# A change to a kernel

A Trainium2 kernel in raw Bass. Each change is traced through the code before it is run; then its result is given, and at the end why.

## The inputs

From the reference program:

~~~python
kernel_name = 'mk_macaron_d1_jaxref_r8_2dbc9f'
~~~

The reference program's inputs, by name, type and shape:

~~~text
L0_attn_q: float32 [2, 512, 512]
L0_attn_w_qkv: float32 [6144, 512]
L0_attn_w_dense: float32 [512, 4096]
L0_ffn_gate_w: float32 [16, 512]
L0_ffn_w_gate_up: float32 [16, 256, 512]
L0_ffn_w_down: float32 [16, 512, 128]
L0_ffn_shared_w_gate_up: float32 [1024, 512]
L0_ffn_shared_w_down: float32 [512, 512]
~~~

## The kernel

This version passes the check below. Parts that the changes do not touch are left out, as marked.

~~~python
from contextlib import ExitStack
from collections import namedtuple
import concourse.bass as bass
from concourse import mybir
F32 = mybir.dt.float32
F32R = mybir.dt.float32r
U32 = mybir.dt.uint32
I32 = mybir.dt.int32
ALU = mybir.AluOpType
ACT = mybir.ActivationFunctionType
AX_X = mybir.AxisListType.X
P = 128
BATCH, SEQ, HID = 2, 512, 512
TOK = BATCH * SEQ
TT = TOK // P
HC = HID // P
NEXP, INTER = 16, 128
NSH = 4
HALF = TT // BATCH
SLOTS = NSH * BATCH
BEFORE = 4
TILES = (2 * TOK + NEXP * (P - 1)) // P
WORDS = TILES // 4 + 1
FIRST_BANKS = range(0, 2)
LAST_BANKS = range(2, 4)
EARLY_TILES = 9
LOADED_HALF = NEXP // 2 * 16
LOADED_ALL = NEXP * 16
ROUNDED = 12582912.0
DOWN_ORDER = (0, 1, 2, 3, 4, 6, 5, 7)
DOWN_AT = {s: DOWN_ORDER.index(s) for s in DOWN_ORDER}
RING = 4
GU = HC * 2 * INTER
FRONT = 2 * INTER
FW = GU + HID
WGU_AT = 20 * GU
HELD_BACK = WGU_AT // FW
KV, G, D = 8, 4, 128
ST = SEQ // P
SCORE_SCALE = float(D) ** -0.5
MASKED = -1.0e30
EPS = 1e-5
TRI = [P * i * (i + 1) // 2 for i in range(ST + 1)]
COL = [0, 512, 896, 1152]
PARTS = ((0, 0), (0, 1), (1, 0))
PRODUCTS = ("a11", "s2", "s3", "a22", "a12", "s1", "s4")
WEIGHT = {"a11": "b11", "s2": "t2", "s3": "t3", "a22": "t4", "a12": "b21", "s1": "t1", "s4": "b22"}
BLOCK = {"a11": (0, 0), "s2": (0, 1), "s3": (1, 1), "a22": (1, 0), "a12": (0, 0), "s1": (1, 1), "s4": (0, 1)}
FRESH = ("a11", "a12", "s1")
NP = len(PRODUCTS)
LEFT = ("a11", "a12", "a22", "s2", "s1", "s3", "s4")
RIGHT = ("b11", "t2", "t3", "t1", "t4", "b21", "b22")
SUMS = ("s3", "s1", "s2", "s4")
DONE = (-8, -7, -5, -3, -1, 0, 2, 4)
LAST = ("a11", "a12", "s2", "s1", "s3", "s4", "a22")
AHEAD_TILES = (2, 3)
LAST_BANK = {"a11": 3, "s2": 3, "s3": 3, "a22": 3, "a12": 2, "s1": 5, "s4": 5}
def build(nc, x_in, ffn_w, gate_w, wq, wkv, wd, out):
    keep = ExitStack()
    with keep:
        def sb(name, shape, dt, stack=keep):
            return stack.enter_context(nc.sbuf_tensor(name, shape, dt))
        def pair(name, shape, stack=keep):
            return [sb(f"{name}_hi", shape, F32R, stack), sb(f"{name}_lo", shape, F32R, stack)]
        def sem(name):
            return keep.enter_context(nc.semaphore(name))
        def sems(prefix, names):
            return namedtuple("Sems", names)(*[sem(f"{prefix}_{n}") for n in names.split()])
        bank = [keep.enter_context(nc.psum_tensor(f"bank{i}", [P, 512], F32)) for i in range(8)]
# ... lines 70 to 85 left out
        earlier = sb("earlier", [P, NEXP, NEXP], F32)
# ... lines 87 to 133 left out
        with ExitStack() as st:
# ... lines 135 to 152 left out
            def left_block(i, parities):
                block = pair(f"left0_{i}_{len(parities)}{parities[0]}", [P, 2 * P], st)
                for b in parities:
                    left0[b][i] = block
            for i in ("a22", "s3"):
                left_block(i, (0, 1))
            for i in ("a12", "s1", "s4"):
                left_block(i, (0,))
            for i in ("a11", "s2"):
                left_block(i, (0, 1))
            left_block("a12", (1,))
            vT = sb("vT", [P, SEQ], F32, st)
            vv = [pair(f"vv{b}", [P, ST - 1, D], st) for b in range(2)]
# ... lines 166 to 180 left out
        x_rows = nc.dram_tensor("x_rows", [TILES * P, HID], F32).ap()
        y_rows = nc.dram_tensor("y_rows", [TILES * P, HID], F32).ap()
        loaded = sems("loaded", "x0 x1 x2 x3 gate q kv d")
        consts = sems("consts", "mem ident below earlier counts fold ranks zero causal0 causal")
        NORMS = 3
# ... lines 186 to 199 left out
        att = sems("att", "w_hi w_lo proj_mm proj_hi proj_out s_mm masked exp inv normed t_mm t_hi t_lo "
                          "pv_mm o_mm added v_first left_hi left_lo left_sum right_hi right_lo right_sum")
        stored = sem("stored")
        def wait(eng, s, value):
            if isinstance(value, int) and value <= 0:
                return
            eng.wait_ge(s, value)
# ... lines 207 to 209 left out
        def ab_of(s):
            return ab[0 if s == SLOTS - 1 else s % 2]
        def gate_weights(e):
            return wgu_odd if e % 2 else wgu
        def down_weights(e):
            return wdn_late if e == NSH - 1 else wdn
        def norm_bank(n, t):
            if n == 1:
                return t
            return 1 if (n, t) == (2, 1) else 4 + t % 4
        def copies(n, k, count):
            return 16 * (n * len(range(k, TILES, RING)) + count)
        def places(eng, it, loads=False):
            word = eng.value_load(tile_w[0:1, bass.ds(it, 1)], min_val=0, max_val=NEXP ** (RING + 2) - 1)
            at = [(word >> 4 * k & NEXP - 1) * FW for k in range(RING + 2)]
            if not loads:
                return at, None
            late = [(word >> 4 * (k - 1) if k else word << 4) & LOADED_HALF for k in range(RING + 2)]
            return at, [e + LOADED_HALF for e in late]
        def tile_steps(step):
            for j in range(TILES + 1):
                step(j // RING, j % RING)
        def next_word(it, k):
            return k == RING - 1 and it < TILES // RING
        def exists(s, first, last):
            return first <= s <= last if isinstance(s, int) else True
        def att_slots(eng, slot):
            for k in range(8):
                slot(0, k)
            with eng.Fori(1, KV - 1) as g:
                for k in range(8):
                    slot(g, k)
            for k in range(8 + 1):
                slot(KV - 1, k)
        def att_tail(slot, first, last):
            for k in range(8 + first, 8 + last + 1):
                slot(KV - 1, k)
        UNITS = KV * BATCH * G
        def products(g, k):
            u = 8 * g + k
            if isinstance(u, int) and u > UNITS:
# ... lines 251 to 253 left out
                return []
            if not exists(u, 5, UNITS):
                return []
            first = 2 * ((k - 5) % 4)
# ... lines 258 to 260 left out
        def quad_of(g, k):
            return 2 * g + (k - 5) // 4
        def left(i, head_pair, b):
            return left1[i] if head_pair else left0[b][i]
        def last_read(i, g, k, head_pair):
            quad = 2 * g + (k - 1) // 4
            b = (k - 1) // 4 % 2
            back = 1 if head_pair or left0[0][i] is left0[1][i] else 2
            return NP * (quad - back) + PRODUCTS.index(i) + 1
        def evacuated(g, k):
            quad, r = 2 * g + k // 4, k % 4
            if r == 0:
                return att.left_lo, 2 * NP * (quad - 1) + NP + 1
            if r == 1:
                return att.left_sum, 2 * len(SUMS) * quad
            if r == 2:
                return att.left_lo, 2 * NP * quad + 1
            return att.left_sum, 2 * len(SUMS) * quad + len(SUMS)
        PROJ_AHEAD = 4
        QPOS = (0, 1, 3, 5)
        def qpos(u, r, among=QPOS):
            return r if isinstance(u, int) and u >= UNITS - G else among[r]
        XPOS = (None, 2, 4, 6)
        def first_cuts(cut, first=0, last=2 + G):
            flat = "p c d -> p (c d)"
            for n, (w, raw) in enumerate([(wks, raw_kv[:, 0]), (wvs, raw_kv[:, 1])]
                                         + [(wqs[r], raw_q[:, r]) for r in range(G)]):
                if first <= n < last:
                    cut(w[0][:].rearrange(flat), w[1][:].rearrange(flat), raw.rearrange(flat), n + 1)
        def cuts(g, k, cut):
            flat = "p c d -> p (c d)"
            base = 6 + 6 * g
            if exists(8 * g + k, 0, UNITS - 9):
                if k == 3:
                    cut(wks[0][:].rearrange(flat), wks[1][:].rearrange(flat), raw_kv[:, 0].rearrange(flat), base + 1)
                    cut(wvs[0][:].rearrange(flat), wvs[1][:].rearrange(flat), raw_kv[:, 1].rearrange(flat), base + 2)
                if 4 <= k <= 7:
                    r = k - 4
                    cut(wqs[r][0][:].rearrange(flat), wqs[r][1][:].rearrange(flat), raw_q[:, r].rearrange(flat),
                        base + 3 + r)
# ... lines 301 to 303 left out
            def load_x(pair_at):
                s = (loaded.x0, loaded.x1, loaded.x2, loaded.x3)[pair_at]
                part = slice(2 * pair_at, 2 * pair_at + 2)
                sp.dma_start(x[:, part, :], xv[:, part, :]).then_inc(s, 16)
            def load_shared(n, e):
                f = ffn[n]
                if e >= 2:
                    sp.wait_ge(f.dn_hi, e - 1)
                    sp.wait_ge(f.dn_lo, e - 1)
                sp.dma_start(raw_w[e % 2][:], ffn_w[NEXP + e]).then_inc(raw_loaded[e % 2], 16)
            def load_tile(n, it, k):
                j = 4 * it + k
                wait(sp, moe[n].x_mm, j - RING + 1)
                sp.dma_start(xn[:, k, :], x_rows[bass.ds(j * P, P), :]).then_inc(tile_in[k], 16)
            def store_tile(n, it, k):
                j = 4 * it + k
                sp.wait_ge(moe[n].y_out, j + 1)
                sp.dma_start(y_rows[bass.ds(j * P, P), :], xn[:, RING + k, :]).then_inc(tile_out[k], 16)
# ... lines 322 to 340 left out
                def load_expert(e):
                    if e == HELD_BACK:
                        sp.wait_ge(ffn[n].u_mm, 4)
                    sp.dma_start(experts[:, e * FW:(e + 1) * FW], ffn_w[e]).then_inc(moe[n].weights, 16)
                def first_half_there():
                    sp.wait_ge(moe[n].weights, LOADED_HALF)
                def some(*experts_at):
                    if n == 0:
                        for e in experts_at:
                            load_expert(e)
# ... lines 351 to 440 left out
            def low_gu(n, e):
                pool.wait_ge(ffn[n].gu_hi, e + 1)
                w = gate_weights(e)
                nc.gpsimd.tensor_tensor(w[1][:].rearrange("p c k i -> p (c k i)"), raw_w[e % 2][:, 0:GU],
                                        w[0][:].bitcast(F32).rearrange("p c k i -> p (c k i)"),
                                        ALU.subtract).then_inc(ffn[n].gu_lo, 1)
            def low_dn(n, e):
                pool.wait_ge(ffn[n].dn_hi, e + 1)
                nc.gpsimd.tensor_tensor(wdn[1][:], raw_w[e % 2][:, GU:FW], wdn[0][:].bitcast(F32),
                                        ALU.subtract).then_inc(ffn[n].dn_lo, 1)
            def routed(n):
                base = n * TILES
                def back(par, at, count):
                    pool.wait_ge(tile_part.back_hi, base + count)
                    nc.gpsimd.tensor_tensor(tback[par][1][:], experts[:, bass.ds(at + FRONT, GU - FRONT)],
                                            tback[par][0][:].bitcast(F32),
                                            ALU.subtract).then_inc(tile_part.back_lo, 1)
                def step(it, k):
                    nonlocal at
                    j, par = 4 * it + k, k % 2
                    if j <= TILES - 2:
                        back(1 - par, at[k + 2], j + 2)
                    if next_word(it, k):
                        at, _ = places(pool, it + 1)
# ... lines 465 to 507 left out
                def low(i):
                    n = RIGHT.index(i)
                    pool.wait_ge(att.right_hi, NP * g + n + 1)
                    if i in ("t1", "t2", "t3", "t4"):
                        pool.wait_ge(att.right_sum, 4 * g + ("t1", "t3", "t2", "t4").index(i) + 1)
                    nc.gpsimd.tensor_tensor(right[i][1][:], raw_b[i], right[i][0][:].bitcast(F32),
                                            ALU.subtract).then_inc(att.right_lo, 1)
                def combined(i, a, b):
                    nc.gpsimd.tensor_tensor(raw_b[i], raw_b[a], raw_b[b], ALU.subtract).then_inc(att.right_sum, 1)
# ... lines 517 to 533 left out
            def low_part(hi, lo, raw, count):
                wait(pool, att.w_hi, count)
                nc.gpsimd.tensor_tensor(lo, raw, hi.bitcast(F32), ALU.subtract).then_inc(att.w_lo, 1)
# ... lines 537 to 546 left out
        def _(act):
            def roots(n, h):
                act.wait_ge(norm[n].var, 2 * h + 1 if n == 2 else h + 1)
                part = slice(HALF * h, HALF * h + HALF)
                nc.scalar.activation(root[:, part], rvar[:, part], ACT.Sqrt).then_inc(norm[n].root, 1)
            def scaled(n, h):
                act.wait_ge(norm[n].var, 2 * h + 2)
                for t in range(HALF * h, HALF * h + HALF):
                    nc.scalar.activation(xn[:, t, :], x[:, t, :], ACT.Identity, bias=newt[:, t:t + 1],
                                         scale=rstd[:, t:t + 1]).then_inc(norm[n].mul, 1)
            def turned_norm(n, h):
                for t in range(HALF * h, HALF * h + HALF):
                    act.wait_ge(norm[n].transposed, t + 1)
                    nc.scalar.activation(xnT[0][:, :, t * P:(t + 1) * P],
                                         bank[norm_bank(n, t)][:].rearrange("p (c t) -> p c t", c=HC),
                                         ACT.Copy).then_inc(norm[n].hi, 1)
            def router(n):
                for b in range(BATCH):
                    act.wait_ge(route[n].logits, b + 1)
                    nc.scalar.activation(logT[b], bank[1 + 2 * b][0:2 * NEXP, :],
                                         ACT.Copy).then_inc(route[n].out, 1)
            def weigh(n):
                act.wait_ge(route[n].sub, 1)
                nc.scalar.activation(ratio[:], below_top[:], ACT.Exp).then_inc(route[n].exp, 1)
            def cut_gu(n, e):
                f = ffn[n]
                act.wait_ge(raw_loaded[e % 2], 16 * (n * NSH // 2 + e // 2 + 1))
                wait(act, f.u_mm, 2 * (e - 1))
                if e == NSH - 1:
                    act.wait_ge(moe[n].y_mm, TILES)
                nc.scalar.activation(gate_weights(e)[0][:].rearrange("p c k i -> p (c k i)"), raw_w[e % 2][:, 0:GU],
                                     ACT.Copy).then_inc(f.gu_hi, 1)
            def cut_dn(n, e):
                f = ffn[n]
                if e < NSH - 1:
                    wait(act, f.d_mm, 4 * 2 * e)
                nc.scalar.activation(down_weights(e)[0][:], raw_w[e % 2][:, GU:FW], ACT.Copy).then_inc(f.dn_hi, 1)
            def gate(n, s):
                f = ffn[n]
                act.wait_ge(f.g_mm, s + 1)
                wait(act, f.act_lo, s - 1)
                if s == 1:
                    act.wait_ge(route[n].turned, 1)
                nc.scalar.activation(sg[s % 2][:], bank[s % 2][:], ACT.Silu).then_inc(f.silu, 1)
            def high(n, s):
                f = ffn[n]
                act.wait_ge(f.mul, s + 1)
                wait(act, f.d_mm, 4 * (s - 1))
                nc.scalar.activation(ab_of(s)[0][:], sg[s % 2][:], ACT.Copy).then_inc(f.act_hi, 1)
            def shared(n, first, last):
                for s in range(first, last):
                    if s % 2 and s // 2 + 1 < NSH:
                        cut_gu(n, s // 2 + 1)
                    gate(n, s)
                    if s == SLOTS - 3:
                        cut_dn(n, NSH - 1)
                    high(n, s)
                    if s == 2:
                        cut_dn(n, 1)
# ... lines 606 to 608 left out
                def turned(par, count):
                    act.wait_ge(m.x_mm, count)
                    nc.scalar.activation(xT[par][0][:].rearrange("p c t -> p (c t)"), bank[2 + par][:],
                                         ACT.Copy).then_inc(m.x_out, 1)
                def front(at):
                    nc.scalar.activation(tfront[0][:], experts[:, bass.ds(at, FRONT)],
                                         ACT.Copy).then_inc(tile_part.front_hi, 1)
                def back(par, at, there):
                    act.wait_ge(m.weights, there)
                    nc.scalar.activation(tback[par][0][:], experts[:, bass.ds(at + FRONT, GU - FRONT)],
                                         ACT.Copy).then_inc(tile_part.back_hi, 1)
# ... lines 620 to 648 left out
            def high_part(hi, lo, raw, count):
                nc.scalar.activation(hi, raw, ACT.Copy).then_inc(att.w_hi, 1)
            def attention():
                def high_parts(g, k):
                    u = 8 * g + k
                    if k == 3 and exists(u, 0, UNITS - 9):
                        act.wait_ge(loaded.kv, 16 * (g + 2))
                        act.wait_ge(att.proj_mm, PROJ_AHEAD + 7 * (2 * g) + XPOS[2] + 1)
                    if 4 <= k <= 7 and exists(u, 0, UNITS - 9):
                        act.wait_ge(loaded.q, 16 * (g + 2))
                        act.wait_ge(att.proj_mm, PROJ_AHEAD + 7 * (2 * g + (k - 1) // 4) + QPOS[(k - 1) % 4] + 1)
                    for i in {2: ("b11",), 3: ("t2", "t3"), 4: ("t1",), 5: ("t4", "b21"), 6: ("b22",)}.get(k, ()):
                        right_hi(g, i)
                    cuts(g, k, high_part)
                def right_hi(g, i):
                    if i == "b11":
                        act.wait_ge(loaded.d, 16 * (g + 1))
                    if i in ("t1", "t2", "t3", "t4"):
                        act.wait_ge(att.right_sum, 4 * g + ("t1", "t3", "t2", "t4").index(i) + 1)
                    used = {w: n for n, w in enumerate(WEIGHT[p] for p in PRODUCTS)}[i]
                    wait(act, att.o_mm, NP * (2 * g - 1) + used + 1)
                    nc.scalar.activation(right[i][0][:], raw_b[i], ACT.Copy).then_inc(att.right_hi, 1)
                def left_hi(g, k, i, src):
                    head_pair, b = ((k - 1) // 2) % 2, (k - 1) // 4 % 2
                    quad = 2 * g + (k - 1) // 4
                    if i in SUMS:
                        act.wait_ge(att.left_sum, len(SUMS) * (2 * quad + head_pair) + SUMS.index(i) + 1)
                    wait(act, att.o_mm, last_read(i, g, k, head_pair))
                    nc.scalar.activation(left(i, head_pair, b)[0][:], src, ACT.Copy).then_inc(att.left_hi, 1)
                def heads(g, k):
                    u = 8 * g + k
                    act.wait_ge(att.pv_mm, u)
                    if k % 2:
                        wait(act, att.left_lo, NP * (4 * g + k // 2))
                        nc.scalar.activation(first_o[:], bank[1][:], ACT.Copy)
                        left_hi(g, k, "a11", bank[1][:, 0:2 * P])
                    else:
                        left_hi(g, k, "a12", bank[1][:, 0:2 * P])
                        left_hi(g, k, "a22", bank[1][:, 2 * P:])
                        left_hi(g, k, "s2", first_o[:, 0:2 * P])
                        left_hi(g, k, "s1", first_o[:, 2 * P:])
                        left_hi(g, k, "s3", o_diff[:])
                def turned_hi(u, n, lo_col, hi_col, b):
                    act.wait_ge(att.t_mm, 3 * u + n + 1)
                    if n == 0:
                        wait(act, att.pv_mm, u)
                    if n == 2:
                        nc.scalar.activation(pT_last[:], bank[b][:, hi_col - lo_col:hi_col - lo_col + P], ACT.Copy)
                    nc.scalar.activation(pT[0][:, lo_col:hi_col], bank[b][:, 0:hi_col - lo_col],
                                         ACT.Copy).then_inc(att.t_hi, 1)
                def query(src):
                    nc.scalar.activation(q_first[:], src[:, 0:P], ACT.Copy)
                    nc.scalar.activation(qT[0][:, P:], src[:, P:], ACT.Copy).then_inc(att.proj_hi, 1)
                def key(b):
                    nc.scalar.activation(k_first[b][:], bank[0][:, 0:P], ACT.Copy)
                    nc.scalar.activation(kT[b][0][:], bank[0][:], ACT.Copy).then_inc(att.proj_hi, 1)
                def value(b):
                    nc.scalar.activation(v_last[b][:], bank[0][:, 3 * P:], ACT.Copy)
                    nc.scalar.activation(vv[b][0][:, 0:3, :].rearrange("p c d -> p (c d)"), bank[0][:, 0:3 * P],
                                         ACT.Copy).then_inc(att.proj_hi, 1)
# ... lines 709 to 804 left out
        def _(dve):
# ... lines 806 to 810 left out
                def then(ins):
                    count[0] += 1
                    ins.then_inc(norm_chain, 1)
                    dve.wait_ge(norm_chain, count[0])
# ... lines 815 to 837 left out
            def statistics_ahead():
                dve.wait_ge(att.added, NP * (2 * KV - 1) - 1)
                for t in AHEAD_TILES:
                    nc.vector.bn_stats(stats[:, t, :], x[:, t, :]).then_inc(norm_chain, 1)
# ... lines 842 to 852 left out
                    return
                for t in range(HALF * h, HALF * h + HALF):
                    nc.vector.tensor_scalar(xn[:, t, :], x[:, t, :], mv[:, t, 0:1], rstd[:, t:t + 1], ALU.subtract,
                                            ALU.mult).then_inc(s.mul, 1)
            def normalise(n, h):
                scaled(n, h, statistics(n, h))
            def turned_norm(n, h, first=0, last=HALF):
                s = norm[n]
                for t in range(HALF * h + first, HALF * h + last):
                    dve.wait_ge(s.hi, t + 1)
                    nc.vector.tensor_tensor(xnT[1][:, :, t * P:(t + 1) * P],
                                            bank[norm_bank(n, t)][:].rearrange("p (c t) -> p c t", c=HC),
                                            xnT[0][:, :, t * P:(t + 1) * P].bitcast(F32),
                                            ALU.subtract).then_inc(s.lo, 1)
            def router(n):
                s = route[n]
                count = [0]
                def then(ins):
                    count[0] += 1
                    ins.then_inc(s.chain, 1)
                    dve.wait_ge(s.chain, count[0])
                logits = bank[7][:, 0:TT * NEXP].rearrange("p (t e) -> p t e", e=NEXP)
                dve.wait_ge(s.turned, 1)
                then(nc.vector.tensor_copy(scores[:], logits))
                for t in range(TT):
                    last = nc.vector.max(top8[:, t, :], scores[:, t, :])
                then(last)
                for t in range(TT):
                    last = nc.vector.max_index(idx8[:, t, :], top8[:, t, :], scores[:, t, :])
                then(last)
                then(nc.vector.tensor_copy(idxf[:], idx8[:]))
                dve.wait_ge(consts.counts, 1)
                for m in range(2):
                    then(nc.vector.tensor_tensor(hot[:, m], counts[:, 0:NEXP].unsqueeze(1).to_broadcast([P, TT, NEXP]),
                                                 idxf[:, :, m:m + 1].to_broadcast([P, TT, NEXP]), ALU.is_equal))
                nc.vector.tensor_tensor(chosen[:], hot[:, 0], hot[:, 1], ALU.add).then_inc(s.chosen, 1)
                nc.vector.tensor_tensor(below_top[:], top8[:, :, 1], top8[:, :, 0], ALU.subtract).then_inc(s.sub, 1)
                return then
            def place(n, then):
                s = route[n]
                rank = bank[2][:, 0:TT * NEXP].rearrange("p (t e) -> p t e", e=NEXP)
                total = bank[2][:, TT * NEXP:(TT + 1) * NEXP]
                dve.wait_ge(s.ranked, 1)
                then(nc.vector.tensor_scalar(ntile[:], total, 1.0 / P, (P - 1) / (2.0 * P), ALU.mult, ALU.add))
                then(nc.vector.tensor_scalar(ntile[:], ntile[:], ROUNDED, -ROUNDED, ALU.add, ALU.add))
                then(nc.vector.tensor_tensor(wide[:, 0:NEXP, :], earlier[:],
                                             ntile[:].unsqueeze(1).to_broadcast([P, NEXP, NEXP]), ALU.mult))
                then(nc.vector.tensor_reduce(ahead[:], wide[:, 0:NEXP, :], AX_X, ALU.add))
                nc.vector.tensor_tensor(upto[:], ahead[:], ntile[:], ALU.add)
                then(nc.vector.scalar_tensor_tensor(out=spot[:], in0=ahead[:].unsqueeze(1).to_broadcast([P, TT, NEXP]),
                                                    scalar=float(P), in1=rank, op0=ALU.mult, op1=ALU.add))
                then(nc.vector.tensor_tensor(hot[:], hot[:], spot[:].unsqueeze(1).to_broadcast([P, 2, TT, NEXP]),
                                             ALU.mult))
                then(nc.vector.tensor_reduce(rowf[:], hot[:], AX_X, ALU.add))
                nc.vector.tensor_copy(rows[:].rearrange("p t m -> p m t"), rowf[:]).then_inc(s.rows, 1)
            def tabulate(n, then):
                s = route[n]
                then(nc.vector.tensor_tensor(wide[0:1], counts[0:1].unsqueeze(2).to_broadcast([1, TILES + 3, NEXP]),
                                             upto[0:1].unsqueeze(1).to_broadcast([1, TILES + 3, NEXP]), ALU.is_gt))
                then(nc.vector.tensor_reduce(tilef[:], wide[0:1], AX_X, ALU.add))
                then(nc.vector.tensor_scalar(tilef[:], tilef[:], float(NEXP - 1), None, ALU.min))
                span = RING * (WORDS - 1) + 1
                then(nc.vector.tensor_copy(wordf[:], tilef[:, 0:span:RING]))
                for m in range(1, RING + 2):
                    then(nc.vector.scalar_tensor_tensor(out=wordf[:], in0=tilef[:, m:m + span:RING],
                                                        scalar=float(NEXP ** m), in1=wordf[:], op0=ALU.mult,
                                                        op1=ALU.add))
                then(nc.vector.tensor_copy(tile_w[:], wordf[:]))
                dve.wait_ge(s.exp, 1)
                then(nc.vector.tensor_scalar(tsum[:], ratio[:], 2.0, 2.0, ALU.mult, ALU.add))
                then(nc.vector.reciprocal(wtop[:, :, 0], tsum[:]))
                nc.vector.tensor_tensor(wtop[:, :, 1], wtop[:, :, 0], ratio[:], ALU.mult).then_inc(s.table, 1)
            def low_gu(n, e):
                dve.wait_ge(ffn[n].gu_hi, e + 1)
                w = gate_weights(e)
                nc.vector.tensor_tensor(w[1][:].rearrange("p c k i -> p (c k i)"), raw_w[e % 2][:, 0:GU],
                                        w[0][:].bitcast(F32).rearrange("p c k i -> p (c k i)"),
                                        ALU.subtract).then_inc(ffn[n].gu_lo, 1)
            def low_dn(n, e):
                dve.wait_ge(ffn[n].dn_hi, e + 1)
                w = down_weights(e)
                nc.vector.tensor_tensor(w[1][:], raw_w[e % 2][:, GU:FW], w[0][:].bitcast(F32),
                                        ALU.subtract).then_inc(ffn[n].dn_lo, 1)
            def add_down(n, s, tiles=range(HALF)):
                f = ffn[n]
                for t in tiles:
                    tile = HALF * (s % 2) + t
                    dve.wait_ge(f.d_mm, HALF * DOWN_AT[s] + t + 1)
                    if s < BEFORE:
                        wait(dve, f.added, HALF * (s - 2) + t + 1)
                    else:
                        dve.wait_ge(moe[n].added, 8 * (s % 2) + 4 * (t // 2) + 3 + t % 2)
                    nc.vector.scalar_tensor_tensor(out=x[:, tile, :], in0=bank[4 + t][:], scalar=0.5,
                                                   in1=x[:, tile, :], op0=ALU.mult, op1=ALU.add).then_inc(f.added, 1)
            def multiply(n, s):
                f = ffn[n]
                dve.wait_ge(f.silu, s + 1)
                dve.wait_ge(f.u_mm, s + 1)
                nc.vector.tensor_tensor(sg[s % 2][:], sg[s % 2][:], bank[2 + s % 2][:], ALU.mult).then_inc(f.mul, 1)
            def low(n, s):
                f = ffn[n]
                dve.wait_ge(f.act_hi, s + 1)
                nc.vector.tensor_tensor(ab_of(s)[1][:], sg[s % 2][:], ab_of(s)[0][:].bitcast(F32),
                                        ALU.subtract).then_inc(f.act_lo, 1)
            def shared(n, first, last):
                for s in range(first, last):
                    if s == 1:
                        low_gu(n, 1)
                    if s % 2 and s != 1 and s // 2 + 1 < NSH:
                        low_gu(n, s // 2 + 1)
                    multiply(n, s)
                    low(n, s)
                    if s:
                        add_down(n, s - 1)
                    if s == 2:
                        low_dn(n, 1)
            def routed(n):
                m = moe[n]
                base = n * TILES
                def turned(par, count):
                    dve.wait_ge(m.x_out, count)
                    nc.vector.tensor_tensor(xT[par][1][:].rearrange("p c t -> p (c t)"), bank[2 + par][:],
                                            xT[par][0][:].bitcast(F32).rearrange("p c t -> p (c t)"),
                                            ALU.subtract).then_inc(tile_part.x_lo, 1)
                def front(at, count):
                    dve.wait_ge(tile_part.front_hi, base + count)
                    nc.vector.tensor_tensor(tfront[1][:], experts[:, bass.ds(at, FRONT)],
                                            tfront[0][:].bitcast(F32), ALU.subtract).then_inc(tile_part.front_lo, 1)
                def step(it, k):
                    nonlocal at
                    j, par = 4 * it + k, k % 2
                    if exists(j, 0, TILES - 2):
                        turned(1 - par, j + 2)
                        front(at[k + 2], j + 2)
                    if exists(j, 0, TILES - 1):
                        dve.wait_ge(m.silu, j + 1)
                        nc.vector.tensor_tensor(ht[:], ht[:], bank[par][:, INTER:2 * INTER],
                                                ALU.mult).then_inc(m.mul, 1)
                    if j == 0:
                        add_down(n, BEFORE - 1, LAST_BANKS)
                    if exists(j, 1, TILES):
                        dve.wait_ge(m.y_mm, j)
                        if exists(j, RING + 1, TILES):
                            dve.wait_ge(tile_out[(k - 1) % 4], copies(n, (k - 1) % 4, it + (k - 1) // 4))
                        nc.vector.tensor_copy(xn[:, RING + (k - 1) % 4, :], bank[6 + 1 - par][:]).then_inc(m.y_out, 1)
                    if next_word(it, k):
                        at, _ = places(dve, it + 1)
                dve.wait_ge(route[n].table, 1)
                at, _ = places(dve, 0)
                front(at[1], 1)
                turned(0, 1)
                add_down(n, BEFORE - 1, FIRST_BANKS)
                dve.wait_ge(route[n].scattered, 2 * TT * 16)
                tile_steps(step)
            def combine(n, t):
                for m in range(2):
                    for tile in (t, t + 1):
                        if m == 0:
                            dve.wait_ge(gathered[tile], 2 * 16 * (n + 1))
                            dve.wait_ge(ffn[n].added, HALF * BEFORE)
                        wait(dve, moe[n].added, 2 * t + 2 * m - 1 + tile - t)
                        nc.vector.scalar_tensor_tensor(out=x[:, tile, :], in0=yg[:, tile, m, :],
                                                       scalar=wtop[:, tile, m:m + 1], in1=x[:, tile, :],
                                                       op0=ALU.mult, op1=ALU.add).then_inc(moe[n].added, 1)
            def attention():
                def turned_lo(u, n, lo_col, hi_col, b):
                    dve.wait_ge(att.t_hi, 3 * u + n + 1)
                    nc.vector.tensor_tensor(pT[1][:, lo_col:hi_col], bank[b][:, 0:hi_col - lo_col],
                                            pT[0][:, lo_col:hi_col].bitcast(F32), ALU.subtract).then_inc(att.t_lo, 1)
                def low(dst, src, hi, s):
                    nc.vector.tensor_tensor(dst, src, hi.bitcast(F32), ALU.subtract).then_inc(s, 1)
                def add_product(product, b):
                    i, before, o_bank = product
                    half, c = BLOCK[i]
                    part = x[:, 4 * b + 2 * half:4 * b + 2 * half + 2, c * (HID // 2):(c + 1) * (HID // 2)]
                    dve.wait_ge(att.o_mm, before + 1)
                    if isinstance(before, int) and before >= NP * (2 * KV - 1):
                        for p in [p for p in LAST[:LAST.index(i)] if BLOCK[p] == BLOCK[i]][-1:]:
                            dve.wait_ge(att.added, NP * (2 * KV - 1) + LAST.index(p) + 1)
                    nc.vector.tensor_tensor(part, o_bank[:].rearrange("p (t c) -> p t c", t=2), part,
                                            ALU.add).then_inc(att.added, 1)
                def left_lo(g, k, i, src):
                    head_pair, b = ((k - 1) // 2) % 2, (k - 1) // 4 % 2
                    quad = 2 * g + (k - 1) // 4
                    dve.wait_ge(att.left_hi, NP * (2 * quad + head_pair) + LEFT.index(i) + 1)
                    if i in SUMS:
                        dve.wait_ge(att.left_sum, len(SUMS) * (2 * quad + head_pair) + SUMS.index(i) + 1)
                    block = left(i, head_pair, b)
                    nc.vector.tensor_tensor(block[1][:], src, block[0][:].bitcast(F32),
                                            ALU.subtract).then_inc(att.left_lo, 1)
                def left_sum(dst, a, z, op):
                    nc.vector.tensor_tensor(dst, a, z, op).then_inc(att.left_sum, 1)
                def heads(g, k):
                    u = 8 * g + k
                    dve.wait_ge(att.pv_mm, u)
                    if k % 2:
                        left_lo(g, k, "a11", bank[1][:, 0:2 * P])
                        return
                    first, second = first_o[:, 0:2 * P], first_o[:, 2 * P:]
                    done = len(SUMS) * (4 * g + k // 2 - 1)
                    dve.wait_ge(att.left_hi, NP * (4 * g + k // 2 - 1) + 1)
                    left_sum(o_diff[:], first, second, ALU.subtract)
                    dve.wait_ge(att.left_hi, NP * (4 * g + k // 2 - 1) + LEFT.index("a22") + 1)
                    left_sum(second, bank[1][:, 2 * P:], second, ALU.add)
                    left_lo(g, k, "a12", bank[1][:, 0:2 * P])
                    dve.wait_ge(att.left_sum, done + 2)
                    left_sum(first, second, first, ALU.subtract)
                    left_lo(g, k, "a22", bank[1][:, 2 * P:])
                norm_then = None
                def slot(g, k):
                    nonlocal norm_then
                    u, par, r, b = 8 * g + k, k % 2, k % 4, (k // 4) % 2
                    quad = 2 * g + k // 4
                    if exists(u, 0, UNITS - 1):
                        for n, (i, bk, c) in enumerate(((3, 3, 0), (2, 4, 0), (0, 4, 384), (1, 5, 0))):
                            if n != 2:
                                dve.wait_ge(att.s_mm, 3 * u + (0, 1, 1, 2)[n] + 1)
                                nc.vector.memset(idle[:, n:n + 1], 0.0)
                            w = P * (i + 1)
                            nc.vector.tensor_tensor_reduce(sp_[par][:, TRI[i]:TRI[i + 1]], bank[bk][:, c:c + w],
                                                           causal[:, 512 - w:512], -SCORE_SCALE, 3.0e38, ALU.add,
                                                           ALU.min, nmax[par][:, i:i + 1]).then_inc(att.masked, 1)
                    late = r in (1, 3) and exists(u, 3, UNITS + 1)
                    todo = products(g, k)
                    if isinstance(u, int) and u == UNITS:
                        add_product(todo[-1], b=0)
                        todo = products(g, k + 1)
                    if exists(u, 1, UNITS):
                        turned_lo(u - 1, 0, COL[0], COL[1], 6)
                        turned_lo(u - 1, 1, COL[1], COL[2], 7)
                    if r and todo and exists(u, 0, UNITS):
                        add_product(todo.pop(0), b=(k - 5) // 4 % 2)
                    if late:
                        left_lo(g, k - 1, "s2", first_o[:, 0:2 * P])
                        left_sum(first_o[:, 0:2 * P], bank[1][:, 0:2 * P], first_o[:, 0:2 * P], ALU.subtract)
                    if isinstance(u, int) and u == UNITS:
                        add_product(todo[0], b=1)
                        todo = []
                    if isinstance(u, int) and u > UNITS:
                        adds = {product[0]: product for product in todo}
                        left_lo(g, k - 1, "s1", first_o[:, 2 * P:])
                        scaled(2, 0, norm_then)
                        add_product(adds["a12"], b=1)
                        add_product(adds["s2"], b=1)
                        left_lo(g, k - 1, "s3", o_diff[:])
                        add_product(adds["s1"], b=1)
                        left_lo(g, k - 1, "s4", first_o[:, 0:2 * P])
                        turned_norm(2, 0, 0, 2)
                        add_product(adds["s3"], b=1)
                        turned_norm(2, 0, 2, HALF)
                        add_product(adds["s4"], b=1)
                        norm_then = statistics(2, 1, lambda: add_product(adds["a22"], b=1))
                        return
                    if exists(u, 0, UNITS - 1):
                        dve.wait_ge(att.exp, 4 * u + 4)
                        nc.vector.reciprocal(pinv[par][:], psumr[par][:]).then_inc(att.inv, 1)
                    if exists(u, 1, UNITS):
                        turned_lo(u - 1, 2, COL[2], COL[3], 6)
                    if isinstance(u, int) and u == 0:
                        dve.wait_ge(att.proj_hi, 4)
                        low(qT[1][:, P:], bank[2][:, P:], qT[0][:, P:], att.proj_out)
                        dve.wait_ge(att.proj_hi, 5)
                        low(kT[1][1][:], bank[0][:], kT[1][0][:], att.proj_out)
                    elif exists(u, 0, UNITS - 2):
                        turns = 2 if isinstance(u, int) and u == 1 else qpos(u, r, (0, 1, 3, 4))
                        dve.wait_ge(att.proj_hi, 3 + 6 * quad + turns + 1)
                        low(qT[1][:, P:], bank[0][:, P:], qT[0][:, P:], att.proj_out)
                    if isinstance(u, int) and u == UNITS - 1:
                        add_product(todo.pop(0), b=0)
                    if late:
                        left_lo(g, k - 1, "s1", first_o[:, 2 * P:])
                        left_lo(g, k - 1, "s3", o_diff[:])
                        left_lo(g, k - 1, "s4", first_o[:, 0:2 * P])
                    for product in todo:
                        add_product(product, b=(k - 5) // 4 % 2)
                    if isinstance(u, int) and u == UNITS - 1:
                        statistics_ahead()
                    if isinstance(u, int) and u == UNITS:
                        norm_then = statistics(2, 0, lambda: heads(g, k))
                    elif exists(u, 1, UNITS):
                        heads(g, k)
                    if exists(u, 2, UNITS - 5):
                        if r == 1:
                            dve.wait_ge(att.proj_hi, 3 + 6 * quad + 2 + 1)
                            low(kT[1 - b][1][:], bank[0][:], kT[1 - b][0][:], att.proj_out)
                        if r == 2:
                            dve.wait_ge(att.proj_mm, PROJ_AHEAD + 7 * quad + XPOS[2] + 1)
                            nc.vector.tensor_copy(vT[:], bank[0][:]).then_inc(att.proj_out, 1)
                        if r == 3:
                            dve.wait_ge(att.proj_hi, 3 + 6 * quad + 5 + 1)
                            low(vv[1 - b][1][:, 0:3, :].rearrange("p c d -> p (c d)"), bank[0][:, 0:3 * P],
                                vv[1 - b][0][:, 0:3, :].rearrange("p c d -> p (c d)"), att.proj_out)
                dve.wait_ge(consts.causal, 1)
                dve.wait_ge(att.proj_hi, 1)
                low(kT[0][1][:], bank[0][:], kT[0][0][:], att.proj_out)
                then = statistics(1, 1)
                dve.wait_ge(att.proj_hi, 2)
                low(qT[1][:, P:], bank[1][:, P:], qT[0][:, P:], att.proj_out)
                scaled(1, 1, then)
                dve.wait_ge(att.proj_hi, 3)
                nc.vector.tensor_tensor(vv[0][1][:, 0:3, :].rearrange("p c d -> p (c d)"), bank[0][:, 0:3 * P],
                                        vv[0][0][:, 0:3, :].bitcast(F32).rearrange("p c d -> p (c d)"),
                                        ALU.subtract).then_inc(att.proj_out, 2)
                turned_norm(1, 1)
                att_slots(dve, slot)
                att_tail(slot, 1, 1)
                return norm_then
            def feed_forward(n, norm_then):
                if n == 0:
                    normalise(2 * n, 0)
                    turned_norm(2 * n, 0)
                    low_gu(n, 0)
                    normalise(2 * n, 1)
                else:
                    scaled(2 * n, 1, norm_then)
                if n == 0:
                    dve.wait_ge(once.gate_hi, 1)
                    nc.vector.tensor_tensor(gw[:, :, 1, :], gw_raw[:], gw[:, :, 0, :].bitcast(F32),
                                            ALU.subtract).then_inc(once.gate_lo, 1)
                turned_norm(2 * n, 1)
                low_dn(n, 0)
                shared(n, 0, 1)
                then = router(n)
                place(n, then)
                shared(n, 1, 2)
                tabulate(n, then)
                shared(n, 2, BEFORE)
                multiply(n, BEFORE)
                routed(n)
                low(n, BEFORE)
                low_gu(n, NSH - 1)
                multiply(n, BEFORE + 1)
                low(n, BEFORE + 1)
                dve.wait_ge(ffn[n].dn_lo, NSH - 1)
                low_dn(n, NSH - 1)
                combine(n, 0)
                multiply(n, SLOTS - 2)
                low(n, SLOTS - 2)
                combine(n, 2)
                add_down(n, SLOTS - 2)
            feed_forward(0, None)
            then = statistics(1, 0)
            multiply(0, SLOTS - 1)
            scaled(1, 0, then)
            low(0, SLOTS - 1)
            turned_norm(1, 0)
            combine(0, 4)
            combine(0, 6)
            add_down(0, SLOTS - 1)
            feed_forward(1, attention())
            multiply(1, SLOTS - 1)
            low(1, SLOTS - 1)
            combine(1, 4)
            combine(1, 6)
            add_down(1, SLOTS - 1)
        @block.tensor
        def _(pe):
            def turn_norm(n, h):
                if n == 0:
                    pe.wait_ge(consts.ident, 1)
                for t in range(HALF * h, HALF * h + HALF):
                    pe.wait_ge(norm[n].mul, t + 1)
                    if n != 1:
                        wait(pe, norm[n].lo, t - 3)
                    for c in range(HC):
                        last = nc.tensor.transpose(bank[norm_bank(n, t)][:, c * P:(c + 1) * P], xn[:, t, c * P:(c + 1) * P],
                                                   ident[:])
                    last.then_inc(norm[n].transposed, 1)
            def router(n):
                if n == 0:
                    pe.wait_ge(once.gate_lo, 1)
                    pe.wait_ge(consts.fold, 2)
                for b in range(BATCH):
                    pe.wait_ge(norm[2 * n].lo, HALF * (b + 1))
                    for c in range(HC):
                        nc.tensor.matmul(bank[1 + 2 * b][0:2 * NEXP, :], gw[:, c].rearrange("p a e -> p (a e)"),
                                         xnT[0][:, c, b * SEQ:(b + 1) * SEQ],
                                         start=(c == 0), stop=False, skip_group_check=True)
                        last = nc.tensor.matmul(bank[1 + 2 * b][0:NEXP, :], gw[:, c, 0, :],
                                                xnT[1][:, c, b * SEQ:(b + 1) * SEQ],
                                                start=False, stop=(c == HC - 1), skip_group_check=True)
                    last.then_inc(route[n].logits, 1)
                for t in range(TT):
                    if t % HALF == 0:
                        pe.wait_ge(route[n].out, t // HALF + 1)
                    last = nc.tensor.matmul(bank[7][:, t * NEXP:(t + 1) * NEXP],
                                            logT[t // HALF][:, t % HALF * P:(t % HALF + 1) * P], fold[:],
                                            start=True, stop=True)
                last.then_inc(route[n].turned, 1)
            def first_gate_up(n):
                f = ffn[n]
                for m, (a, b) in enumerate(PARTS):
                    if m == 0:
                        pe.wait_ge(f.gu_hi, 1)
                        pe.wait_ge(norm[2 * n].hi, HALF)
                    elif m == 1:
                        pe.wait_ge(norm[2 * n].lo, HALF)
                    else:
                        pe.wait_ge(f.gu_lo, 1)
                    for half, done in ((0, f.g_mm), (1, f.u_mm)):
                        if n == 1 and m == 0:
                            if half == 0:
                                pe.wait_ge(att.added, NP * (2 * KV - 1))
                            else:
                                pe.wait_ge(att.added, NP * (2 * KV - 1) + LAST.index("a12") + 1)
                        for c in range(HC):
                            last = nc.tensor.matmul(bank[2 * half][:], gate_weights(0)[a][:, c, half, :], xnT[b][:, c, 0:SEQ],
# ... lines 1260 to 1280 left out
            def down(n, s, tiles=range(HALF)):
# ... lines 1282 to 1286 left out
                for t in tiles:
                    if not second:
                        wait(pe, f.added, HALF * (s - 1) + t + 1)
                    if s == 0 and t == 3:
                        pe.wait_ge(route[n].chosen, 1)
                    for m, (a, b) in enumerate(PARTS):
                        last = nc.tensor.matmul(bank[4 + t][:], ab_of(s)[a][:, t * P:(t + 1) * P],
                                                w[b][:], start=(m == 0 and not second), stop=(m == 2 and not first),
                                                skip_group_check=True)
                    last.then_inc(f.d_mm, 1)
# ... lines 1297 to 1309 left out
            def turn(n, k, it, par, count):
                pe.wait_ge(tile_in[k], copies(n, k, it + 1))
                wait(pe, tile_part.x_lo, n * TILES + count - 2)
                for c in range(HC):
                    last = nc.tensor.transpose(bank[2 + par][:, c * P:(c + 1) * P], xn[:, k, c * P:(c + 1) * P],
                                               ident[:])
                last.then_inc(moe[n].x_mm, 1)
# ... lines 1317 to 1319 left out
                def turn_hidden(j, par):
                    pe.wait_ge(m.mul, j)
                    if isinstance(j, int) and j <= 2:
                        pe.wait_ge(ffn[n].added, HALF * (BEFORE - 1) + j)
                    wait(pe, m.h_out, j - 1)
                    nc.tensor.transpose(bank[4 + 1 - par][:, 0:P], ht[:], ident[:]).then_inc(m.h_mm, 1)
# ... lines 1326 to 1362 left out
            def attention():
                def project(w, b, before, into=bank[0]):
                    wait(pe, att.proj_out, before)
                    m = 0
                    for c in range(HC):
                        for a, z in PARTS:
                            last = nc.tensor.matmul(into[:], w[a][:, c, :], xnT[z][:, c, b * SEQ:(b + 1) * SEQ],
                                                    start=(m == 0), stop=(m == 3 * HC - 1))
                            m += 1
                    last.then_inc(att.proj_mm, 1)
                def turn_value(before):
                    wait(pe, att.proj_out, before)
                    for j in range(ST):
                        last = nc.tensor.transpose(bank[0][:, j * P:(j + 1) * P], vT[:, j * P:(j + 1) * P], ident[:])
                    last.then_inc(att.proj_mm, 1)
                def turn(par, j, b, at):
                    for i in range(j, ST):
                        last = nc.tensor.transpose(bank[b][:, at + (i - j) * P:at + (i - j + 1) * P],
                                                   sp_[par][:, TRI[i] + j * P:TRI[i] + (j + 1) * P], ident[:])
                    return last
                def dense(product, g, k, head_pairs=(0, 1)):
# ... lines 1384 to 1386 left out
                    pe.wait_ge(att.right_lo, NP * (quad // 2 if isinstance(quad, int) else g - (k < 5)) + n + 1)
                    pe.wait_ge(att.left_lo, 2 * NP * quad + NP * head_pairs[-1] + LEFT.index(i) + 1)
                    fresh = i in FRESH
                    if isinstance(before, int) and before > NP * (2 * KV - 1):
                        chain = [p for p in LAST if LAST_BANK[p] == LAST_BANK[i] and LAST.index(p) < LAST.index(i)]
                        if chain:
                            pe.wait_ge(att.added, NP * (2 * KV - 1) + LAST.index(chain[-1]) + 1)
                        elif i == "a12":
                            pe.wait_ge(att.added, NP * (2 * KV - 2) + PRODUCTS.index("a12") + 1)
                        else:
                            pe.wait_ge(att.masked, 4 * UNITS)
                    elif not isinstance(before, int) or o_bank is bank[2] or i == "s4":
                        wait(pe, att.added, before)
                    for head_pair in head_pairs:
# ... lines 1401 to 1410 left out
                def slot(g, k):
# ... lines 1412 to 1436 left out
                    if isinstance(u, int) and u == UNITS:
                        dense(todo.pop(), g, k)
                        last_products = products(g, k + 1)
                        dense(last_products[LAST.index("a12")], g, k + 1, (0,))
                        dense(last_products[LAST.index("s1")], g, k + 1, (0,))
                    if exists(u, 1, UNITS):
# ... lines 1443 to 1462 left out
                    if isinstance(u, int) and u > UNITS:
                        dense(todo[LAST.index("s2")], g, k, (0,))
                        for product in todo[1:]:
                            if product[0] == "s3":
                                pe.wait_ge(att.left_sum, 4 * len(SUMS) * KV)
                                turn_norm(2, 0)
                            dense(product, g, k, (1,) if product[0] in ("a12", "s1", "s2") else (0, 1))
                        todo = []
                    if exists(u, 1, UNITS):
# ... lines 1472 to 1517 left out
            def keep_busy(count):
                for _ in range(count):
                    nc.tensor.transpose(bank[0][:, 0:P], ident[:], ident[:])
# ... lines 1521 to 1556 left out
def _layout(np, q, w_qkv, w_dense, gate, w_gate_up, w_down, sh_gate_up, sh_down):
    gu = w_gate_up.reshape(NEXP, 2, INTER, HC, P).transpose(0, 4, 3, 1, 2).reshape(NEXP, P, GU)
    sgu = sh_gate_up.reshape(2, NSH, INTER, HC, P).transpose(1, 4, 3, 0, 2).reshape(NSH, P, GU)
    dn = w_down.transpose(0, 2, 1)
    sdn = sh_down.reshape(HID, NSH, INTER).transpose(1, 2, 0)
    ffn_w = np.concatenate([np.concatenate([gu, dn], 2), np.concatenate([sgu, sdn], 2)], 0)
    gate_w = gate.reshape(NEXP, HC, P).transpose(2, 1, 0)
    nq = KV * G * D
    wq = w_qkv[:nq].reshape(KV, G, D, HC, P).transpose(0, 4, 1, 3, 2)
    wkv = w_qkv[nq:].reshape(2, KV, D, HC, P).transpose(1, 4, 0, 3, 2)
    wd = w_dense.reshape(HID, KV, G, D).transpose(1, 3, 2, 0)
    return dict(x=q.reshape(TOK, HID), ffn_w=ffn_w, gate_w=gate_w, wq=wq, wkv=wkv, wd=wd)
def kernel(**inputs):
# ... lines 1570 to 1577 left out
    for name, v in laid.items():
        arrays[f"in_{name}"] = np.ascontiguousarray(v)
        args.append(nc.dram_tensor(f"in_{name}", v.shape, mybir.dt.from_np(v.dtype), kind="ExternalInput").ap())
    out = nc.dram_tensor("out_x", (TOK, HID), F32, kind="ExternalOutput").ap()
# ... lines 1582 to 1585 left out
~~~

## The check

Each version is built for the chip and then run in the instruction-level simulator with its race detector on. The run must end, and the outputs must be finite and agree with the reference within bounds. A version can fail by a data race, a semaphore race, a deadlock, NaN or inf, wrong values, a read of memory that it has not written, or a refusal by the build. The simulator fills memory that was never written with NaN and refuses most reads of bytes that still belong to an earlier tile.

## Change 1, to the kernel above

~~~diff
--- before.py
+++ after.py
@@ -1050,11 +1050,15 @@
                         return
                     first, second = first_o[:, 0:2 * P], first_o[:, 2 * P:]
                     done = len(SUMS) * (4 * g + k // 2 - 1)
+                    last = isinstance(u, int) and u == UNITS
+                    if last:
+                        left_lo(g, k, "a12", bank[1][:, 0:2 * P])
                     dve.wait_ge(att.left_hi, NP * (4 * g + k // 2 - 1) + 1)
                     left_sum(o_diff[:], first, second, ALU.subtract)
                     dve.wait_ge(att.left_hi, NP * (4 * g + k // 2 - 1) + LEFT.index("a22") + 1)
                     left_sum(second, bank[1][:, 2 * P:], second, ALU.add)
-                    left_lo(g, k, "a12", bank[1][:, 0:2 * P])
+                    if not last:
+                        left_lo(g, k, "a12", bank[1][:, 0:2 * P])
                     dve.wait_ge(att.left_sum, done + 2)
                     left_sum(first, second, first, ALU.subtract)
                     left_lo(g, k, "a22", bank[1][:, 2 * P:])
~~~

### Trace

1. The diff has two hunks, both in the Vector engine's `heads(g, k)`, even-k path.
- Hunk 1 adds `last` (true only for integer u == UNITS = 8·2·4 = 64) and issues `left_lo(g, k, "a12", bank[1][:, 0:2 * P])` first. It touches bank[1] columns 0:256, the left block a12 hi/lo, `att.left_hi` (wait) and `att.left_lo` (increment).
- Hunk 2 guards the old call with `if not last`, so it is dropped at u = 64.

2. Which trips change? Inside `Fori`, g is a register, so `last` is false. For g = 0 (u = 2, 4, 6) and g = 7 (u = 58, 60, 62) `last` is also false, and the stream is unchanged. Only g = 7, k = 8 differs, reached through `statistics(2, 0, lambda: heads(g, k))`. The body of `statistics` is mostly left out and is not guessed at.

3. Numbers at g = 7, k = 8. head_pair = (7//2) % 2 = 1, b = 7//4 % 2 = 1, quad = 14 + 1 = 15. The block is `left1["a12"]`.
- `left_lo` waits for left_hi ≥ 7·(30+1) + LEFT.index("a12") + 1 = 217 + 2 = 219.
- The old first wait is left_hi ≥ 7·(28+4−1) + 1 = 218.
- The a22 wait is 217 + 2 + 1 = 220.
- done = 4·31 = 124.

4. Can Vector now block on an increment that depends on it? The new first wait is for 219 in place of 218. On ScalarE at k = 8, `left_hi(g, k, "a12", ...)` is the first call after `act.wait_ge(att.pv_mm, u)`. "a12" is not in SUMS, so it has no left_sum wait. Its only other wait is o_mm ≥ `last_read` = 7·(15−1) + 4 + 1 = 103, a product of quad 14. Previously Vector issued only `left_sum(o_diff...)` before waiting for 220. That sum (count 125) feeds ScalarE's s3 copy, which comes after a12 and a22. TensorE's left_sum wait `4 * len(SUMS) * KV` = 128 sits in the u > UNITS tail. The old code therefore reached 220 with nothing from this `heads` except o_diff, and increment 219 precedes 220. No cycle forms.

5. Is there a PSUM bank conflict? The Trainium skill, page "PSUM — Partial Sum Buffer", states that two engines on one bank and quadrant at once collide. This includes a ScalarE read against a VectorE read, and it holds for disjoint columns. ScalarE's order at k = 8:
- `left_hi(g, k, "a12", bank[1][:, 0:2 * P])` raises left_hi to 219.
- `left_hi(g, k, "a22", bank[1][:, 2 * P:])` reads bank[1] columns 256:512 on all 128 partitions and raises left_hi to 220.

In the passing code, Vector's first bank[1] read in this path follows `dve.wait_ge(att.left_hi, ... LEFT.index("a22") + 1)` = 220. The o_diff sum ahead of that wait reads only `first_o` in SBUF. The remaining ScalarE copies (s2, s1, s3) read SBUF, so that wait kept the two engines apart on bank 1.

6. In the changed code, Vector's `tensor_tensor(block[1][:], src, ...)` reads bank[1][:, 0:256] after only `pv_mm` ≥ 64 and left_hi ≥ 219. Does anything hold ScalarE's a22 copy? "a22" is not in SUMS. Its o_mm wait is 98 + 3 + 1 = 102, already met by the 103 waited for just before. Increment 219 releases Vector while ScalarE's a22 read of the same bank is next in its queue and free to run. No printed semaphore orders the two reads in either direction. The wait for 220 now comes after the Vector read. This is an unordered ScalarE/VectorE pair on bank 1, in all four quadrants.

7. Data of the moved instruction. bank[1] is complete by `dve.wait_ge(att.pv_mm, u)`. `block[0]` is written by increment 219, which is waited for. The overwrite of `block[1]` against quad 14's matmuls is covered through ScalarE's wait on o_mm ≥ 103, ahead of 219. The operands are unchanged, with one PSUM input, so they remain legal.

8. Semaphore counts. The left_lo order stays a11 (218), a12 (219), a22 (220), matching LEFT, because no other left_lo increment lies between the old and new positions. The left_sum order is unchanged, and `dve.wait_ge(att.left_sum, done + 2)` = 126 still precedes `left_sum(first, second, first)`. Removing the old call removes only a wait for 219, which 220 already implied. `dense` waiting for left_lo ≥ 210 + 7 + 2 = 219 gets the same instruction, earlier. The later bank[1] reads keep their counts.

9. Weighing. Values, counts and liveness close in steps 4, 7 and 8. The one open fault is step 6: the hoisted Vector read of bank 1 is unordered with ScalarE's a22 read of that bank, and the missing order is present on every schedule. The remaining doubt is whether the detector flags read against read on disjoint columns, which the Trainium skill does not say for the simulator. The forecast is a PSUM bank conflict at u = 64.

Verdict before the run: it fails with a data race (chance of passing: 22 in 100).

### Result

The version failed with a data race.

~~~text
PsumBankConflict: PSUM bank conflict (core 0): DVE READ(bank1) and the earlier Activation READ(bank1) both use PSUM bank 1, partitions 0-31, and nothing orders them: the earlier instruction is Activation instruction #1266 and engine DVE is only synchronized with Activation instructions through #1265.
Prior Instruction I-4196 : ACT Activation wait:S[att_o_mm]>=102 out=[dt.float32r@left1_a22_hi_set:[[256, 128], [1, 256]]] in=[dt.float32@bank1_set+256:[[512, 128], [1, 256]], 0, 1, 0] func=ActivationFunctionType.Copy  update:S[att_left_hi]++1
Current Instruction I-7547 : DVE TensorTensor wait:S[att_left_hi]>=219 out=[dt.float32r@left1_a12_lo_set:[[256, 128], [1, 256]]] in=[dt.float32@bank1_set:[[512, 128], [1, 256]], dt.float32@left1_a12_hi_set:[[256, 128], [1, 256]]] op=AluOpType.subtract  update:S[att_left_lo]++1
~~~

## Trying a fix

Step 6 found it: I-7547 waits for 219, so it knows Activation only through #1265, the a12 copy. I-4196 (#1266) is the a22 copy, whose increment makes 220. Waiting for 220 before the hoisted read supplies the order and keeps the hoist.

~~~diff
--- before.py
+++ after.py
@@ -1053,4 +1053,5 @@
                     last = isinstance(u, int) and u == UNITS
                     if last:
+                        dve.wait_ge(att.left_hi, NP * (4 * g + k // 2 - 1) + LEFT.index("a22") + 1)
                         left_lo(g, k, "a12", bank[1][:, 0:2 * P])
                     dve.wait_ge(att.left_hi, NP * (4 * g + k // 2 - 1) + 1)
~~~

At g = 7, k = 8 the new wait is 217 + 2 + 1 = 220, so both printed ScalarE reads of bank 1 are finished before Vector reads it. The a12 and a22 copies wait on o_mm and pv_mm, not on o_diff, so no cycle appears in printed lines. Counts of left_lo and left_sum keep their order. The remaining risk is a left-out TensorE wait that needs the o_diff sum earlier, which looks unlikely. Chance of passing: 94 in 100.

The patched version passed the check.

The run confirms that waiting for 220 ahead of the hoisted read cures the fault; the patched version was not run on a chip. The a12 low part still goes before the sums. Given up is its overlap with ScalarE's a22 copy, and `left_sum(o_diff[:], ...)`, which needs 218, now also stands behind 220. ScalarE's a22 copy waiting for the a12 `att.left_lo` count, at u = 64 alone, is another place, untested; on the other trips the a12 low part itself stands behind the a22 count, so the wait would close a cycle there.

## Why change 1 failed

The rule comes from the Trainium skill, page "PSUM — Partial Sum Buffer": two engines on one bank and quadrant at once collide, reads and disjoint columns included. Before the change, the later wait for `LEFT.index("a22")` stood ahead of this read and protected it. On a chip (not run), an overlap would, by that page, raise `PSUM_COLLISION` and could give both readers wrong data.

The trace in hindsight. The forecast before the run was right, and steps 5 and 6 decided it. Step 1 counts two hunks; the printed diff has one, which holds both edits. Step 2's list of the even trips of g = 7 omits u = 56 (k = 0), which also runs this path; `last` is false there too, so that trip is unchanged. The result settles step 9's doubt: the detector reports read against read on disjoint columns of one bank. Step 2 relied on `statistics`, whose body is mostly left out, to call `heads`; I-7547 confirms the call. Step 4 took "a product of quad 14" from partly left-out `products` and `dense`. The trace named no second fault, and the patched version showed none.

To carry over. When an access to PSUM is moved ahead of a wait, list every access of the other engines to that bank and quadrant, other columns and reads included, and check that each is still ordered before or after the moved access, not only the producer of the moved instruction's own operand.
